# A change to a kernel

A Trainium2 kernel in Tile. Each change is traced through the code before it is run; then its result is given, and at the end why.

## The inputs

From the reference program:

~~~python
kernel_name = 'mk_conv_seq_d2_conv_nchw256_b52492'
def setup_inputs(seed: int = 0):
    np.random.seed(seed)
    _w = jnp.asarray
    def _rec_inputs():
        import jax
        import jax.numpy as jnp
        _gk = jax.random.key(seed)
        x = -0.0005207 + 1.001 * jax.random.normal(jax.random.fold_in(_gk, 1), (2, 256, 64, 64), jnp.float32)
        return x
    x = _rec_inputs()
    def _L0_conv_setup():
        import jax, jax.numpy as jnp
        import numpy as np
        C = 256
        NUM_HEADS = 4
        REDUCTION = 4
        RED = C // REDUCTION
        HEAD_DIM = RED // NUM_HEADS
        SCALE = HEAD_DIM ** (-0.5)
        LN_EPS = 1e-05
        key = jax.random.key(seed)
        ks = jax.random.split(key, 9)
        B, H, W = (2, 64, 64)
        x = jax.random.normal(ks[0], (B, C, H, W), dtype=jnp.float32)
        norm_w = jnp.ones((C,), jnp.float32)
        norm_b = jnp.zeros((C,), jnp.float32)
        qkv_w = jax.random.normal(ks[1], (3 * RED, C), jnp.float32) * C ** (-0.5)
        out_w = jax.random.normal(ks[2], (C, RED), jnp.float32) * RED ** (-0.5)
        conv1_w = jax.random.normal(ks[3], (C // 2, C), jnp.float32) * C ** (-0.5)
        conv1_b = jax.random.normal(ks[4], (C // 2,), jnp.float32) * 0.01
        conv2_w = jax.random.normal(ks[5], (1, C // 2), jnp.float32) * (C // 2) ** (-0.5)
        conv2_b = jax.random.normal(ks[6], (1,), jnp.float32) * 0.01
        gamma = jnp.ones((1,), jnp.float32) * 0.5
        return {'x': x, 'norm_w': norm_w, 'norm_b': norm_b, 'qkv_w': qkv_w, 'out_w': out_w, 'conv1_w': conv1_w, 'conv1_b': conv1_b, 'conv2_w': conv2_w, 'conv2_b': conv2_b, 'gamma': gamma}
    _L0_conv_all = _L0_conv_setup()
    _L0_conv_in = {k: v for k, v in _L0_conv_all.items() if k in ('norm_w', 'norm_b', 'qkv_w', 'out_w', 'conv1_w', 'conv1_b', 'conv2_w', 'conv2_b', 'gamma', )}
    del _L0_conv_all
    def _L1_conv_setup():
        import jax, jax.numpy as jnp
        import numpy as np
        HEADS = 4
        key = jax.random.key(seed)
        ks = jax.random.split(key, 5)
        return {'x': jax.random.normal(ks[0], (2, 256, 64, 64), dtype=jnp.float32), 'w_qkv': jax.random.normal(ks[1], (768, 256), dtype=jnp.float32) * 0.02, 'b_qkv': jax.random.normal(ks[2], (768,), dtype=jnp.float32) * 0.02, 'w_out': jax.random.normal(ks[3], (256, 256), dtype=jnp.float32) * 0.02, 'b_out': jax.random.normal(ks[4], (256,), dtype=jnp.float32) * 0.02}
    _L1_conv_all = _L1_conv_setup()
    _L1_conv_in = {k: v for k, v in _L1_conv_all.items() if k in ('w_qkv', 'b_qkv', 'w_out', 'b_out', )}
    del _L1_conv_all
    return {
        "x": x,
        "L0_conv_norm_w": _L0_conv_in["norm_w"],
        "L0_conv_norm_b": _L0_conv_in["norm_b"],
        "L0_conv_qkv_w": _L0_conv_in["qkv_w"],
        "L0_conv_out_w": _L0_conv_in["out_w"],
        "L0_conv_conv1_w": _L0_conv_in["conv1_w"],
        "L0_conv_conv1_b": _L0_conv_in["conv1_b"],
        "L0_conv_conv2_w": _L0_conv_in["conv2_w"],
        "L0_conv_conv2_b": _L0_conv_in["conv2_b"],
        "L0_conv_gamma": _L0_conv_in["gamma"],
        "L1_conv_w_qkv": _L1_conv_in["w_qkv"],
        "L1_conv_b_qkv": _L1_conv_in["b_qkv"],
        "L1_conv_w_out": _L1_conv_in["w_out"],
        "L1_conv_b_out": _L1_conv_in["b_out"],
    }
~~~

## The kernel

This version passes the check below. Parts that the changes do not touch are left out, as marked.

~~~python
from contextlib import ExitStack
import concourse.bass as bass
import concourse.tile as tile
from concourse import mybir
from concourse.masks import make_identity
from concourse._compat import with_exitstack
F32 = mybir.dt.float32
AF = mybir.ActivationFunctionType
ALU = mybir.AluOpType
AX = mybir.AxisListType
PSUM = bass.MemoryType.PSUM
P = 128
NB = 512
C = 256
CC = C // P
H = 4
D0 = 16
D1 = 64
PR = H // 2
LN_EPS = 1e-5
@with_exitstack
def conv_attention_kernel(
# ... lines 23 to 40 left out
):
    nc = tc.nc
    B, _, N = x.shape
    NJ = N // NB
    NM = N // P
    PB = NB // P
    const = ctx.enter_context(tc.tile_pool(name="const", bufs=1))
    dram = ctx.enter_context(tc.tile_pool(name="dram", bufs=1, space=bass.MemoryType.DRAM))
    small = ctx.enter_context(tc.tile_pool(name="small", bufs=2))
    own0 = ExitStack()
    const0 = own0.enter_context(tc.tile_pool(name="const0", bufs=1))
    res_pool = own0.enter_context(tc.tile_pool(name="res", bufs=2))
    l0 = own0.enter_context(tc.tile_pool(name="l0", bufs=1))
    l0w = own0.enter_context(tc.tile_pool(name="l0w", bufs=2))
    own_prep = ExitStack()
    xpool = own_prep.enter_context(tc.tile_pool(name="xpool", bufs=4))
    const_prep = own_prep.enter_context(tc.tile_pool(name="const_prep", bufs=1))
    q0 = [
        [dram.tile([P, NB], F32, tag=f"q0_{b}_{j}", name=f"q0_{b}_{j}") for j in range(NJ)]
        for b in range(B)
    ]
    dyn0 = [
        [dram.tile([1, NB], F32, tag=f"dyn0_{b}_{j}", name=f"dyn0_{b}_{j}") for j in range(NJ)]
        for b in range(B)
    ]
    sum0, fac0 = (
        [
            [dram.tile([H, NB], F32, tag=f"{s}_{b}_{j}", name=f"{s}_{b}_{j}") for j in range(NJ)]
# ... lines 69 to 72 left out
    x1 = [
        [dram.tile([C, NB], F32, tag=f"x1_{b}_{j}", name=f"x1_{b}_{j}") for j in range(NJ)]
        for b in range(B)
    ]
    att = [dram.tile([C, N], F32, tag=f"att_{b}", name=f"att_{b}") for b in range(B)]
    def load_x(b, j, pool=xpool, tag="x"):
        t = pool.tile([P, CC, NB], F32, tag=tag, name=f"{tag}_{b}_{j}")
        nc.sync.dma_start(
            out=t, in_=x[b, :, bass.ts(j, NB)].rearrange("(c p) n -> p c n", p=P)
        )
        return t
    xs = {(0, 0): load_x(0, 0)}
    def const_load(shape, src, name, pool=const):
        t = pool.tile(shape, F32, tag=name, name=name)
        nc.scalar.dma_start(out=t, in_=src)
        return t
# ... lines 89 to 98 left out
    c2rep = const_prep.tile([P, 32], F32, tag="c2rep", name="c2rep")
    mean_w = const_prep.tile([P, P], F32, tag="mean_w", name="mean_w")
    nc.gpsimd.memset(mean_w, 1.0 / C)
    eps = const.tile([P, 1], F32, tag="eps", name="eps")
    nc.gpsimd.memset(eps, LN_EPS)
    wpad = []
    for s in range(3):
        t = const_prep.tile([P, CC, P], F32, tag=f"wpad{s}", name=f"wpad{s}")
        nc.gpsimd.memset(t, 0.0)
        wpad.append(t)
    head_one = const.tile([P, 1], F32, tag="head_one", name="head_one")
    nc.gpsimd.memset(head_one, 0.0)
    spread = const0.tile([P, P], F32, tag="spread", name="spread")
# ... lines 112 to 115 left out
    ident = const.tile([P, P], F32, tag="ident", name="ident")
    make_identity(nc, ident)
    def fill_wpad():
        nc.vector.tensor_copy(c2rep, c2.to_broadcast([P, 32]))
        for s in range(3):
            for c in range(CC):
                nc.vector.tensor_copy(
                    wpad[s][:, c, :].rearrange("p (h e) -> p h e", e=32)[:, :, 1 : 1 + D0],
                    qkv_raw[:, c, s * H * D0 : (s + 1) * H * D0].rearrange(
                        "p (h d) -> p h d", d=D0
                    ),
                )
    negmax0 = []
    for i in range(2):
        t = const0.tile([P, PB, P], F32, tag=f"negmax0_{i}", name=f"negmax0_{i}")
        nc.gpsimd.memset(t, 0.0)
        negmax0.append(t)
    def later_load(t, src):
        nc.sync.dma_start(out=t, in_=src)
        return t
    def more_constants():
        gam = later_load(
            const.tile([P, 1], F32, tag="gam", name="gam"), gamma.partition_broadcast(P)
        )
        wo0 = const0.tile([P, C], F32, tag="wo0", name="wo0")
        nc.gpsimd.memset(wo0, 0.0)
        for h in range(H):
            later_load(
                wo0[32 * h + 1 : 32 * h + 1 + D0, :], out_wT[h * D0 : (h + 1) * D0, :]
            )
        return gam, wo0
    def layer1_constants():
        w1 = const.tile([P, CC, 3, C], F32, tag="w1", name="w1")
# ... lines 149 to 156 left out
        wo1 = later_load(
            const.tile([P, CC, C], F32, tag="wo1", name="wo1"), w_outT.rearrange(by_chunk, p=P)
        )
        b1 = const.tile([P, PR, 3], F32, tag="b1", name="b1")
# ... lines 161 to 165 left out
        b1v = later_load(
            const.tile([P, H, D1], F32, tag="b1v", name="b1v"),
            b_qkv_row.rearrange("(h t d) -> t h d", t=3, d=D1)[2].partition_broadcast(P),
        )
        bo1 = later_load(const.tile([P, CC], F32, tag="bo1", name="bo1"), b_out)
        ones = const.tile([P, D1], F32, tag="ones", name="ones")
        nc.gpsimd.memset(ones, 1.0)
        return w1, wo1, b1, b1v, bo1, ones
    seq = tc.keep_in_program_order
    extras = {}
    def at(t, place, step):
        extras.setdefault((t, place), []).append(step)
    def hung(t, place):
        for step in extras.pop((t, place), []):
            step()
# ... lines 181 to 185 left out
    with own0:
        prep = own_prep.enter_context(tc.tile_pool(name="prep", bufs=2))
        own_psum = ExitStack()
        psx = own_psum.enter_context(tc.tile_pool(name="psx", bufs=4, space=PSUM))
        psw = own_psum.enter_context(tc.tile_pool(name="psw", bufs=4, space=PSUM))
        banks = [psx]
        kTs = [l0.tile([P, N], F32, tag=f"kT{b}", name=f"kT_{b}") for b in range(B)]
        vs0 = [l0.tile([P, NM, P], F32, tag=f"v{b}", name=f"v_{b}") for b in range(B)]
        def clear_v(b):
            seq(nc.gpsimd.memset(vs0[b], 0.0))
            ones_at = vs0[b].rearrange("p m (h e) -> p m h e", e=32)[:, :, :, 0:1]
            seq(nc.gpsimd.memset(ones_at, 1.0))
        work, qs0, mxs, pts, avs, dyns, res, facts = {}, {}, {}, {}, {}, {}, {}, {}
        def bank(name):
            return banks[0].tile([P, NB], F32, tag="bank", name=name)
        def prep_bank(name):
            return psw.tile([P, NB], F32, tag="bank", name=name)
        def over_channels(ps, w, xt):
            for c in range(CC):
                seq(nc.tensor.matmul(
                    ps, w[:, c, :], xt[:, c, :], start=(c == 0), stop=(c == CC - 1)
                ))
            return ps
        def prep_load(b, j):
            if (b, j) not in xs:
                xs[b, j] = load_x(b, j)
        def prep_sum(b, j, engine=nc.gpsimd):
            x = xs[b, j]
            both = prep.tile([P, NB], F32, tag="both", name=f"both_{b}_{j}")
            seq(engine.tensor_tensor(both, x[:, 0, :], x[:, 1, :], ALU.add))
            work["both", b, j] = both
        def prep_mean(b, j):
            ps = prep_bank(f"mean_{b}_{j}")
            seq(nc.tensor.matmul(ps, mean_w, work.pop(("both", b, j)), start=True, stop=True))
            work["mean", b, j] = ps
        def prep_center(b, j):
            xc = prep.tile([P, CC, NB], F32, tag="xc", bufs=3, name=f"xc_{b}_{j}")
            sq = prep.tile([P, CC, NB], F32, tag="sq", bufs=1, name=f"sq_{b}_{j}")
            mean = work.pop(("mean", b, j))
            seq(nc.vector.tensor_tensor(
                xc, xs[b, j], mean.unsqueeze(1).to_broadcast([P, CC, NB]), ALU.subtract
            ))
            seq(nc.scalar.activation(sq, xc, AF.Square))
            squares = prep.tile([P, NB], F32, tag="squares", name=f"squares_{b}_{j}")
            seq(nc.gpsimd.tensor_tensor(squares, sq[:, 0, :], sq[:, 1, :], ALU.add))
            work["xc", b, j] = xc
            work["sq", b, j] = squares
        def prep_var(b, j):
            ps = prep_bank(f"var_{b}_{j}")
            sq = work.pop(("sq", b, j))
            seq(nc.tensor.matmul(ps, mean_w, sq, start=True, stop=True))
            work["var", b, j] = ps
        def prep_std(b, j):
            std = prep.tile([P, NB], F32, tag="std", name=f"std_{b}_{j}")
            seq(nc.scalar.activation(std, work.pop(("var", b, j)), AF.Sqrt, bias=eps))
            work["std", b, j] = std
        def prep_rstd(b, j, i):
            std = work["std", b, j]
            seq(nc.vector.reciprocal(std[:, bass.ts(i, P)], std[:, bass.ts(i, P)]))
        def prep_norm(b, j):
            xc = work["xc", b, j]
            std = work.pop(("std", b, j))
            seq(nc.gpsimd.tensor_tensor(
                xc, xc, std.unsqueeze(1).to_broadcast([P, CC, NB]), ALU.mult
            ))
            for c in range(CC):
                seq(nc.gpsimd.tensor_scalar(
                    xc[:, c, :], xc[:, c, :], nw[:, c : c + 1], nb[:, c : c + 1],
                    ALU.mult, ALU.add,
                ))
        def prep_product(b, j, s):
            ps = prep_bank(f"p{s}_{b}_{j}")
            work[s, b, j] = over_channels(ps, wpad[s], work["xc", b, j])
        def prep_keep(b, j, s):
# ... lines 260 to 265 left out
            if (b, j) == (0, 0):
                q = l0w.tile([P, NB], F32, tag="q", bufs=4, name=f"q_{b}_{j}")
                qs0[b, j] = q
            else:
                q = prep.tile([P, NB], F32, tag="qw", name=f"qw_{b}_{j}")
# ... lines 271 to 273 left out
        def prep_values(b, j):
            ps = prep_bank(f"vp_{b}_{j}")
            xc = work.pop(("xc", b, j))
            for i in range(PB):
                for c in range(CC):
                    seq(nc.tensor.matmul(
                        ps[:, bass.ts(i, P)], xc[:, c, bass.ts(i, P)], wpad[2][:, c, :],
                        start=(c == 0), stop=(c == CC - 1),
                    ))
            work["v", b, j] = ps
        def prep_keep_values(b, j):
            ps = work.pop(("v", b, j))
            seq(nc.scalar.copy(
                vs0[b][:, j * PB : (j + 1) * PB, :].rearrange(
                    "p i (h e) -> p i h e", e=32
                )[:, :, :, 1 : 1 + D0],
                ps.rearrange("p (i h e) -> p i h e", h=H, e=32)[:, :, :, 1 : 1 + D0],
            ))
        def prep_gate(b, j):
            work["d1", b, j] = over_channels(prep_bank(f"d1p_{b}_{j}"), c1, xs.pop((b, j)))
        def prep_keep_gate(b, j):
            d1 = prep.tile([P, NB], F32, tag="d1", bufs=5, name=f"d1_{b}_{j}")
            seq(nc.scalar.activation(d1, work["d1", b, j], AF.Relu, bias=c1b))
            work["d1", b, j] = d1
        def prep_dyn(four):
            ps = prep_bank("dynp_{}_{}".format(*four[0]))
            for i, u in enumerate(four):
                seq(nc.tensor.matmul(
                    ps[32 * i : 32 * i + 32, :], c2rep, work.pop(("d1", *u)),
                    start=True, stop=True,
                ))
            rows = prep.tile([P, NB], F32, tag="dyn", bufs=1, name="dynrows_{}_{}".format(*four[0]))
            seq(nc.scalar.activation(rows, ps, AF.Identity, bias=c2b))
            for i, (b, j) in enumerate(four):
                nc.sync.dma_start(out=dyn0[b][j], in_=rows[32 * i : 32 * i + 1, :])
        def load_q(u):
            b, j = u
            if u not in qs0:
                q = l0w.tile([P, NB], F32, tag="q", bufs=4, name=f"q_{b}_{j}")
                nc.sync.dma_start(out=q, in_=q0[b][j])
                qs0[u] = q
        def maxima(x, g):
            u = b, j = units0[x // NM]
            m, i = divmod(x % NM, PB)
            if u not in mxs:
                mxs[u] = small.tile([P, PB * H, NJ], F32, tag="mx0", name=f"mx0_{b}_{j}")
# ... lines 320 to 327 left out
        def fold(u):
            seq(nc.vector.tensor_reduce(
                negmax0[u[1] % 2].rearrange("p i (h e) -> p (i h) e", e=32)[:, :, 0],
                mxs.pop(u), AX.X, ALU.max, negate=True,
            ))
        def turn(u):
            ps = bank("nm0_{}_{}".format(*u))
            for i in range(PB):
                seq(nc.tensor.matmul(
                    ps[:, bass.ts(i, P)], negmax0[u[1] % 2][:, i, :], ident,
                    start=True, stop=True,
                ))
            work["turn"] = ps
        def shift_q(u):
            seq(nc.vector.tensor_add(qs0[u], qs0[u], work.pop("turn")))
        def weigh(t, g):
            u = b, j = units0[t // NM]
            m = t % NM
            pt = l0w.tile([P, 2, NB], F32, tag="p", bufs=4, name=f"p0_{b}_{j}_{m}_{g}")
            for k in range(2):
# ... lines 348 to 352 left out
                else:
                    ps = ps2.tile([P, NB], F32, tag="s", name=f"s0_{b}_{j}_{m}_{h}")
# ... lines 355 to 359 left out
        def gather(t, half):
# ... lines 361 to 363 left out
            if m == 0 and not half:
                avs[u] = psa.tile([P, NB], F32, tag="av", name=f"av0_{b}_{j}")
# ... lines 366 to 378 left out
            if m == NM - 1:
                a = l0w.tile([P, NB], F32, tag="avs", name=f"avs0_{b}_{j}")
                seq(nc.scalar.copy(a, avs[u]))
                avs[u] = a
        def load_residual(u):
            b, j = u
            res[u] = load_x(b, j, res_pool, "res")
            if u == units0[-1]:
                dyns[u] = l0w.tile([P, NB], F32, tag="dyn", bufs=1, name=f"dyn_{b}_{j}")
                nc.sync.dma_start(out=dyns[u], in_=dyn0[b][j].partition_broadcast(P))
                return
            dyns[u] = small.tile([P, NB // 32], F32, tag="dyn16", name=f"dyn_{b}_{j}")
# ... lines 391 to 396 left out
        def send_sums(u):
            b, j = u
            for h in range(H):
                nc.sync.dma_start(
                    out=sum0[b][j][h : h + 1, :], in_=avs[u][32 * h : 32 * h + 1, :]
                )
            f = small.tile([P, NB // 32], F32, tag="f16", name=f"f16_{b}_{j}")
            nc.sync.dma_start(out=f, in_=sum0[b][j].rearrange(by_row, c=NB // 32))
            facts[u] = f
        def factor(u):
# ... lines 407 to 411 left out
            f = l0w.tile([P, NB], F32, tag="f", bufs=1, name=f"f0_{b}_{j}")
# ... lines 413 to 418 left out
        def scale_all(u):
            seq(nc.gpsimd.tensor_tensor(avs[u], avs[u], facts.pop(u), ALU.mult))
        def sums(u):
            b, j = u
            ps = bank(f"sums0_{b}_{j}")
            seq(nc.tensor.matmul(ps, spread, avs[u], start=True, stop=True))
            f = l0w.tile([P, NB], F32, tag="f", bufs=1, name=f"f0_{b}_{j}")
            facts[u] = f, ps
        def keep_sums(u):
            f, ps = facts[u]
            seq(nc.scalar.copy(f, ps))
        def invert(u, i):
            f, _ = facts[u]
            seq(nc.vector.reciprocal(f[:, bass.ts(i, P)], f[:, bass.ts(i, P)]))
        def scale(u):
            f, _ = facts.pop(u)
            seq(nc.gpsimd.tensor_tensor(f, f, dyns.pop(u), ALU.mult))
            seq(nc.gpsimd.tensor_tensor(avs[u], avs[u], f, ALU.mult))
        def project(u, c):
            b, j = u
            ps = bank(f"o0_{b}_{j}_{c}")
            seq(nc.tensor.matmul(ps, wo0[:, bass.ts(c, P)], avs[u], start=True, stop=True))
            work["o", c] = ps
        def add_x(u, c):
            xt = res[u]
            seq(nc.vector.scalar_tensor_tensor(
                xt[:, c, :], work.pop(("o", c)), gam, xt[:, c, :], ALU.mult, ALU.add
            ))
        def finish(u):
            b, j = u
            avs.pop(u)
            xt = res.pop(u)
            seq(nc.scalar.activation(xt, xt, AF.Tanh, scale=0.5))
            seq(nc.gpsimd.tensor_scalar(xt, xt, 0.5, 0.5, ALU.mult, ALU.add))
            nc.sync.dma_start(out=x1[b][j].rearrange("(c p) n -> p c n", p=P), in_=xt)
# ... lines 454 to 477 left out
        for n in range(len(blocks) + 3):
            def block(k):
                return blocks[n - k] if 0 <= n - k < len(blocks) else None
            def first_maxima(i):
                x = 2 * (n - 3) + i
                if 0 <= x < NM:
                    for g in (1, 0):
                        maxima(x, g)
# ... lines 486 to 521 left out
            if old is not None:
                prep_values(*old)
                prep_keep_values(*old)
            if middle is not None and n % 4 == 0:
                prep_dyn(blocks[n - 4 : n])
            if block(-1) is not None:
                prep_sum(*block(-1))
        own_prep.close()
        own_psum.close()
        own_psum = ExitStack()
        ps1 = own_psum.enter_context(tc.tile_pool(name="ps1", bufs=4, space=PSUM))
        ps2 = own_psum.enter_context(tc.tile_pool(name="ps2", bufs=3, space=PSUM))
        psa = own_psum.enter_context(tc.tile_pool(name="psa", bufs=1, space=PSUM))
        banks[0] = ps1
        gam, wo0 = more_constants()
        w1, wo1, b1, b1v, bo1, ones = layer1_constants()
        l1o = own1.enter_context(tc.tile_pool(name="l1o", bufs=1, side="right"))
        l1x = own1.enter_context(tc.tile_pool(name="l1x", bufs=2, side="right"))
        small_bank = [bank]
        def misc(name):
            return small_bank[0](name)
        def fetch(key, src, tag="xb", bufs=3, pool=l1x):
            t = pool.tile([P, CC, NB], F32, tag=tag, bufs=bufs, name=f"{tag}_{key}")
            nc.sync.dma_start(out=t, in_=src.rearrange("(c p) n -> p c n", p=P))
            loaded[key] = t
        def project_in(ps, xt, g, t, c):
            seq(nc.tensor.matmul(
                ps, w1[:, c, t, bass.ts(g, P)], xt[:, c, :], start=(c == 0), stop=(c == CC - 1)
            ))
        def project_block(xt, g, t, name):
            ps = misc(name)
            for c in range(CC):
                project_in(ps, xt, g, t, c)
            return ps
        def keys(b, g, i, xt):
            k = l1o.tile([P, NB], F32, tag=f"k{i}", name=f"k1_{b}_{g}_{i}")
            ks[b, g, i] = k, project_block(xt, g, 1, f"k1p_{b}_{g}_{i}")
        def keep_keys(b, g, i):
            k, ps = ks[b, g, i]
            seq(nc.vector.tensor_scalar(k, ps, b1[:, g, 1:2], None, ALU.add))
            ks[b, g, i] = k
        def queries(u, xt):
            b, g, j = u
            q = l1x.tile([P, NB], F32, tag="q", name=f"q1_{b}_{g}_{j}")
            qs1[u] = q, project_block(xt, g, 0, f"q1p_{b}_{g}_{j}")
        def keep_queries(u):
            b, g, j = u
            q, ps = qs1[u]
            seq(nc.scalar.activation(q, ps, AF.Identity, bias=b1[:, g, 0:1]))
            qs1[u] = q
        def values_in(ps, xt, g, k):
            for c in range(CC):
                seq(nc.tensor.matmul(
                    ps[:, bass.ts(k, P)], xt[:, c, bass.ts(k, P)], w1[:, c, 2, bass.ts(g, P)],
                    start=(c == 0), stop=(c == CC - 1),
                ))
        def values(b, g, i, xt):
            ps = misc(f"v1p_{b}_{g}_{i}")
            for k in range(PB):
                values_in(ps, xt, g, k)
            vs[b, g, i] = ps
        def keep_values(b, g, i, copy):
            v = l1o.tile([P, PB, 2, D1], F32, tag=f"v{i}", name=f"v1_{b}_{g}_{i}")
            seq(copy(v.rearrange("p i h d -> p (i h d)"), vs[b, g, i]))
            vs[b, g, i] = v
# ... lines 587 to 605 left out
        for t in range(-LEAD0 + NM, max(t for t, _ in extras) + 1):
# ... lines 607 to 620 left out
            if 0 <= t - 1 < END0:
                gather(t - 1, None if whole else 1)
            hung(t, "end")
        assert not extras
        own_psum.close()
    units = [(b, g, j) for b in range(B) for g in range(PR) for j in range(NJ)]
    GS = NM // 2
    NG = NM // GS
    LAG = GS // 2 + 3
    US = NM // 2
    END = len(units) * US
    LATE = len(units) * NM - 2 * LAG
    with (
        tc.tile_pool(name="l1", bufs=2) as l1,
        tc.tile_pool(name="ring", bufs=2 * LAG + 4) as ring,
        tc.tile_pool(name="psp", bufs=2, space=PSUM) as psp,
        tc.tile_pool(name="psb", bufs=1, space=PSUM) as psb,
        tc.tile_pool(name="psv", bufs=1, space=PSUM) as psv,
        tc.tile_pool(name="psm", bufs=1, space=PSUM) as psm,
    ):
        small_bank[0] = lambda name: psm.tile([P, NB], F32, tag="misc", name=name)
        rmax, negs, rows_in, shifts, raws, accs = {}, {}, {}, {}, {}, {}
        avs1, srows, losts, joined, halves = {}, {}, {}, {}, {}
        rts = [None, None]
        outs = {}
        halves_of = {}
        kd, vd = (
            {
                (b, g, i): dram.tile(
                    [P, NB], F32, tag=f"{name}_{b}_{g}_{i}", name=f"{name}_{b}_{g}_{i}"
                )
                for b in range(B) for g in range(PR) for i in range(NJ) if (b, g) != (0, 0)
            }
            for name in ("kd", "vd")
        )
        neg1 = {
            (u, n): dram.tile([2, NB], F32, tag=f"neg_{u}_{n}", name=f"neg_{u[0]}{u[1]}{u[2]}_{n}")
            for u in units for n in range(NG)
        }
        sum1 = {
            u: dram.tile([NG * 2, NB], F32, tag="sum_{}_{}_{}".format(*u), name=f"sum_{u}")
            for u in units
        }
        first, begun, late = {}, set(), {}
        def quarter(ps, xt, w, q):
            c, cols = q % 2, bass.ts(q // 2, NB // 2)
            for k in range(2):
                r = slice(k * D1, (k + 1) * D1)
                seq(nc.tensor.matmul(
                    ps[r, cols], w[:, c, r], xt[:, c, cols], start=(c == 0), stop=(c == CC - 1),
                ))
        def next_keys(b, g, i, q):
            if q == 0:
                halves_of["k"] = misc(f"k1p_{b}_{g}_{i}")
            quarter(halves_of["k"], loaded["kv", b, g, i], w1[:, :, 1, bass.ts(g, P)], q)
        def store_keys(b, g, i):
            k = l1.tile([P, NB], F32, tag="kv", name=f"k1s_{b}_{g}_{i}")
            seq(nc.scalar.activation(
                k, halves_of.pop("k"), AF.Identity, bias=b1[:, g, 1:2]
            ))
            nc.sync.dma_start(out=kd[b, g, i], in_=k)
        def next_values(b, g, i, q):
            if q % 2 == 0:
                halves_of["vp"] = misc(f"v1p_{b}_{g}_{i}_{q}")
            ps, xt = halves_of["vp"], loaded["kv", b, g, i]
            for c in range(CC):
                for k in range(2):
                    r = slice(k * D1, (k + 1) * D1)
                    seq(nc.tensor.matmul(
                        ps[r, bass.ts(q, P)], xt[:, c, q * P + k * D1 : q * P + (k + 1) * D1],
                        w1[:, c, 2, bass.ts(g, P)], start=(c == 0), stop=(c == CC - 1),
                    ))
        def store_values(b, g, i, half):
            if half == 0:
                halves_of["v"] = l1.tile([P, NB], F32, tag="kv", name=f"v1s_{b}_{g}_{i}")
            v, cols = halves_of["v"], bass.ts(half, NB // 2)
            seq(nc.scalar.copy(v[:, cols], halves_of.pop("vp")[:, cols]))
            if half == 1:
                loaded.pop(("kv", b, g, i))
                nc.sync.dma_start(out=vd[b, g, i], in_=v)
        def load_keys(b, g, i):
            k = l1o.tile([P, NB], F32, tag=f"k{i}", name=f"k1_{b}_{g}_{i}")
            nc.sync.dma_start(out=k, in_=kd[b, g, i])
            ks[b, g, i] = k
        def load_values(b, g, i):
            v = l1o.tile([P, PB, 2, D1], F32, tag=f"v{i}", name=f"v1_{b}_{g}_{i}")
            nc.sync.dma_start(out=v.rearrange("p i h d -> p (i h d)"), in_=vd[b, g, i])
            vs[b, g, i] = v
        def next_queries(u, q):
            b, g, j = u
            if q == 0:
                qt = l1x.tile([P, NB], F32, tag="q", name=f"q1_{b}_{g}_{j}")
                qs1[u] = qt
            if q % 2 == 0:
                halves_of["q"] = misc(f"q1p_{b}_{g}_{j}_{q}")
            quarter(halves_of["q"], loaded["q", u], w1[:, :, 0, bass.ts(g, P)], q)
        def keep_next_queries(u, half):
            cols = bass.ts(half, NB // 2)
            seq(nc.scalar.activation(
                qs1[u][:, cols], halves_of.pop("q")[:, cols], AF.Identity,
                bias=b1[:, u[1], 0:1],
            ))
            if half == 1:
                loaded.pop(("q", u))
        def score(t):
            u = b, g, j = units[t // NM]
            m = t % NM
            if t < 2 * GS // 2 and t % 3 == 2:
                ps = psb.tile([P, 2, NB], F32, tag="shift", name=f"s1_{b}_{g}_{j}_{m}")
            else:
                ps = psp.tile([P, 2, NB], F32, tag="pair", name=f"s1_{b}_{g}_{j}_{m}")
# ... lines 732 to 738 left out
        def keep(t, ps):
            u = b, g, j = units[t // NM]
            m = t % NM
            raw = ring.tile([P, 2, NB], F32, tag="raw", name=f"raw_{b}_{g}_{j}_{m}")
            raws[t] = raw
            n = m // GS
            if m > 0:
                before = raws[t - 1] if m == 1 else rmax[u, (m - 1) // GS]
                if (u, n) not in rmax:
                    rmax[u, n] = l1.tile([P, 2, NB], F32, tag="rmax", name=f"rmax_{b}_{g}_{j}_{n}")
                seq(nc.vector.tensor_tensor(rmax[u, n], ps, before, ALU.max))
            seq(nc.scalar.copy(raw, ps))
        def turn_max(u, n, k):
            b, g, j = u
            if (u, n) == (units[-1], NG - 1):
                if k == 0:
                    late["turns"] = psp.tile([P, 2, NB], F32, tag="pair", name="last_turns")
# ... lines 756 to 763 left out
        def fold(u, n, k):
            b, g, j = u
            if k == 0:
                negs[u, n] = small.tile(
                    [P, 2, PB], F32, tag="negs", bufs=2 * NG, name=f"negs_{b}_{g}_{j}_{n}"
                )
                rows_in[u, n] = l1.tile(
# ... lines 771 to 781 left out
        def lose(u):
            b, g, j = u
            lost = small.tile([P, 2, PB], F32, tag="lost", name=f"lost_{b}_{g}_{j}")
            seq(nc.gpsimd.tensor_tensor(lost, negs.pop((u, 1)), negs.pop((u, 0)), ALU.subtract))
            losts[u] = lost
        def place_shift(u, n):
            b, g, j = u
            ps = psb.tile([P, 2, NB], F32, tag="shift", name=f"shift_{b}_{g}_{j}_{n}")
            row = rows_in.pop((u, n))
            seq(nc.scalar.copy(
                ps.rearrange("p k (a i m) -> p (k a) i m", m=P, i=2),
                row.rearrange("p k (a m i) -> p (k a) i m", m=P, i=2),
            ))
            shifts[u, n] = ps
        def shift(t):
            u = units[t // NM]
            seq(nc.vector.tensor_tensor(
                raws[t], raws[t], shifts[u, t % NM // GS], ALU.add
            ))
        def on_tensor(t):
            return t >= LATE and (t // 2 % 2 == 1 or t == 2 * END - 3)
        def weigh(t):
# ... lines 804 to 812 left out
            elif (u, n) not in accs:
                accs[u, n] = l1.tile(
# ... lines 815 to 819 left out
        def late_sums(of):
            if "sums" not in late:
                late["sums"] = psp.tile([P, 2, NB], F32, tag="pair", name="late_sums")
            t = of[1] if of[1] is not None else of[0]
            u, n = (units[t // NM], t % NM // GS) if t is not None else (units[-1], 0)
            for k in range(2):
                for i in range(2):
                    if of[i] is None and (i == 1 or n == 1 and t != 2 * END - 3):
                        continue
                    p = raws[of[i]] if of[i] is not None else accs[u, n]
                    r = D1 * i + 32 * k
                    seq(nc.tensor.matmul(
                        late["sums"][r : r + 32, n, :], ones[:, :32], p[:, k, :],
                        start=(n, r) not in begun, stop=True, skip_group_check=True,
                    ))
                    begun.add((n, r))
        def gather(t):
            u = b, g, j = units[t // NM]
            m = t % NM
            n = m // GS
            if m % GS == 0:
                avs1[u, n] = psv.tile([P, NB], F32, tag="av", name=f"av1_{b}_{g}_{j}_{n}")
            v = vs[b, g, m // PB]
            for k in range(2):
                seq(nc.tensor.matmul(
                    avs1[u, n][k * D1 : (k + 1) * D1, :], v[:, m % PB, k, :], raws[t][:, k, :],
                    start=(m % GS == 0), stop=(m % GS == GS - 1),
                ))
            if on_tensor(t) and t % 2 == 1 and t != 2 * END - 1:
                late_sums((t - 1, t) if on_tensor(t - 1) else (None, t))
            elif t == 2 * END - 2:
                late_sums((t, t + 1))
            raws.pop(t - 2, None)
            if m % GS == GS - 1:
                a = l1.tile([P, NB], F32, tag="avs", name=f"avs1_{b}_{g}_{j}_{n}")
                seq(nc.scalar.copy(a, avs1.pop((u, n))))
                avs1[u, n] = a
        def total(u):
            b, g, j = u
            srows[u] = misc(f"sum1_{b}_{g}_{j}")
            for n in range(NG):
                for k in range(2):
                    r = D1 * n + 32 * k
                    seq(nc.tensor.matmul(
                        srows[u][r : r + 32, :], ones[:, :32], accs[u, n][:, k, :],
                        start=True, stop=True,
                    ))
        def keep_total(u):
            b, g, j = u
            row = l1.tile([P, NB], F32, tag="kv", name=f"srow_{b}_{g}_{j}")
            seq(nc.scalar.copy(
                row.rearrange("p (a m i) -> p a i m", m=P, i=2),
                srows[u].rearrange("p (a i m) -> p a i m", m=P, i=2),
            ))
            for m in range(2 * NG):
                nc.sync.dma_start(out=sum1[u][m : m + 1, :], in_=row[32 * m : 32 * m + 1, :])
            s = small.tile([P, NG, 2, PB], F32, tag="sums1", name=f"sums1_{b}_{g}_{j}")
# ... lines 877 to 881 left out
            seq(nc.scalar.activation(losts[u], losts[u], AF.Exp, scale=D1**-0.5))
        def turned(a, name):
            ps = misc(name)
            for i in range(PB):
                seq(nc.tensor.transpose(ps[:, bass.ts(i, P)], a[:, bass.ts(i, P)], ident))
            return ps.rearrange("p (i k d) -> p k i d", k=2, d=D1)
        def last_lost(u):
            lose(u)
            seq(nc.scalar.activation(losts[u], losts[u], AF.Exp, scale=D1**-0.5))
        def keep_late(n):
            late["row"] = l1o.tile([P, NB], F32, tag=f"k{n}", name=f"late_row_{n}")
            seq(nc.scalar.copy(late["row"], late["sums"][:, n, :]))
        def turn_late(n):
            ps = late["turned"] = misc(f"late_turned_{n}")
            for i in range(PB):
                seq(nc.tensor.transpose(
                    ps[:, bass.ts(i, P)], late["row"][:, bass.ts(i, P)], ident
                ))
        def add_late(u, n):
            s = small.tile([P, 2, PB], F32, tag="late", name=f"late_{n}")
# ... lines 902 to 912 left out
        def weighted(f):
            return f.unsqueeze(3).to_broadcast([P, 2, PB, D1])
        def first_rows(u):
            r = late["rows"] = l1.tile([P, 2, PB, D1], F32, tag="rows", name="rows_last_0")
            seq(nc.vector.tensor_tensor(r, avs1.pop((u, 0)), weighted(losts[u]), ALU.mult))
        def last_rows(u):
            b, g, j = u
            r = l1.tile([P, 2, PB, D1], F32, tag="rows", name="rows_last_1")
            seq(nc.vector.tensor_tensor(r, avs1.pop((u, 1)), late["rows"], ALU.add))
# ... lines 922 to 924 left out
            for k in range(2):
                queue = (nc.sync, nc.scalar)[k]
                seq(nc.vector.tensor_tensor(r[:, k], r[:, k], f[:, k], ALU.mult))
                seq(nc.vector.tensor_tensor(r[:, k], r[:, k], bias[:, k], ALU.add))
                queue.dma_start(
                    out=to[2 * g + k, bass.ts(j, NB), :].rearrange("(i q) d -> q i d", q=P),
                    in_=r[:, k, :, :],
                )
                c, n = (2 * g + k) * D1 + j * NB // D1, NB // D1
                for i in range(NJ // 2):
                    queue.dma_start(
                        out=last_att[i][c % P : c % P + n, :, :].rearrange("p i n -> p (i n)"),
                        in_=att[b][c : c + n, bass.ts(i, 2 * NB)],
                    )
        def add_sums(u):
            s, lost = srows[u], losts[u]
            seq(nc.gpsimd.tensor_tensor(s[:, 0], s[:, 0], lost, ALU.mult))
            seq(nc.gpsimd.tensor_tensor(s[:, 1], s[:, 1], s[:, 0], ALU.add))
        def factors(u):
            b, g, j = u
            f = small.tile([P, NG, 2, PB], F32, tag="f1", name=f"f1_{b}_{g}_{j}")
            seq(nc.vector.reciprocal(f[:, 1], srows.pop(u)[:, 1]))
            seq(nc.gpsimd.tensor_tensor(f[:, 0], f[:, 1], losts.pop(u), ALU.mult))
            joined[u] = f
        def turn_sums(u, n):
            avs1[u, n] = turned(avs1[u, n], "turned_{}_{}_{}_{}".format(*u, n))
        def rows(u, n):
            b, g, j = u
            ps = avs1.pop((u, n))
            r = l1.tile([P, 2, PB, D1], F32, tag="rows", name=f"rows_{b}_{g}_{j}_{n}")
            seq(nc.vector.tensor_tensor(
                r, ps, joined[u][:, n].unsqueeze(3).to_broadcast([P, 2, PB, D1]), ALU.mult
            ))
            if n == 1:
                halves[u] = r
                bias = b1v[:, 2 * g : 2 * g + 2, :].unsqueeze(2).to_broadcast([P, 2, PB, D1])
                seq(nc.gpsimd.tensor_tensor(r, r, bias, ALU.add))
                return
            joined.pop(u)
            seq(nc.gpsimd.tensor_tensor(r, r, halves.pop(u), ALU.add))
            to = att[b].rearrange("(h q) (s d) -> h (q s) d", h=H, d=D1)
            for k in range(2):
                nc.sync.dma_start(
                    out=to[2 * g + k, bass.ts(j, NB), :].rearrange("(i q) d -> q i d", q=P),
                    in_=r[:, k, :, :],
                )
        def project_out(b, j, o, q):
            if q == 0 or o == 1 and q == 2:
                outs["ps"] = misc(f"o1_{b}_{j}_{o}_{q}")
            quarter(outs["ps"], loaded["ao", b, j], wo1[:, :, bass.ts(o, P)], q)
        def output(b, j, o, part):
            if part != 1:
                outs["y"] = l1.tile([P, NB], F32, tag="kv", name=f"y1_{b}_{j}_{o}")
            y, cols = outs["y"], slice(0, NB) if part == 2 else bass.ts(part, NB // 2)
            seq(nc.scalar.activation(
                y[:, cols], outs.pop("ps")[:, cols], AF.Identity, bias=bo1[:, o : o + 1]
            ))
            if part == 0:
                return
            xt = loaded["xo", b, j]
            seq(nc.gpsimd.tensor_tensor(xt[:, o, :], xt[:, o, :], y, ALU.add))
# ... lines 986 to 989 left out
        def fetch_output(b, j):
            fetch(("xo", b, j), x1[b][j], "xo", 1, l1)
            fetch(("ao", b, j), att[b][:, bass.ts(j, NB)], "ao", 1, l1)
        for n, u in enumerate(units):
# ... lines 994 to 1001 left out
            if n < len(units) - NJ:
# ... lines 1003 to 1008 left out
                for i, step in enumerate((t0 + 8, t0 + 11)):
                    at(step, "start", lambda to=to, i=i: store_values(*to, i))
                t1 = (n // NJ * NJ + NJ - 1) * US
                at(t1 + 2 * j + 2, "start", lambda to=to: load_keys(*to))
                at(t1 + 2 * j + 3 + LAG, "start", lambda to=to: load_values(*to))
            for k in range(NG):
                t1 = t0 + (k + 1) * GS // 2
                places = ("early", "early" if (u, k) == (units[-1], NG - 1) else "late")
                for i, place in enumerate(places):
                    at(t1, place, lambda u=u, k=k, i=i: turn_max(u, k, i))
                    at(t1, f"{place} end", lambda u=u, k=k, i=i: fold(u, k, i))
                at(t1 + 2, "end", lambda u=u, k=k: place_shift(u, k))
            t1 = t0 + US + GS // 2
            if u != units[-1]:
                at(t1 + 4, "late", lambda u=u: total(u))
                at(t1 + 5, "start", lambda u=u: keep_total(u))
                at(t1 + 1, "late", lambda u=u: lose(u))
                at(t1 + 7, "late end", lambda u=u: add_sums(u))
                at(t1 + 8, "end", lambda u=u: factors(u))
                for place, k in (("early", 1), ("late", 0)):
                    at(t1 + 9, place, lambda u=u, k=k: turn_sums(u, k))
                    at(t1 + 9, f"{place} end", lambda u=u, k=k: rows(u, k))
            else:
                at(END + 1, "late", lambda u=u: last_lost(u))
                at(END + 4, "early", lambda u=u: late_sums((None, None)))
                at(END + 4, "early end", lambda u=u: keep_late(0))
                at(END + 5, "early", lambda u=u: turn_late(0))
                at(END + 5, "early end", lambda u=u: add_late(u, 0))
                at(END + 6, "early", lambda u=u: turn_sums(u, 0))
                at(END + 6, "early end", lambda u=u: first_rows(u))
                at(END + LAG, "late", lambda u=u: turn_late(1))
                at(END + LAG, "late", lambda u=u: add_late(u, 1))
                at(END + LAG, "late", lambda u=u: turn_sums(u, 1))
                at(END + LAG, "late", lambda u=u: last_rows(u))
            if n >= len(units) - NJ:
                b0 = B - 2
                at(t0 - 1, "start", lambda b0=b0, j=j: fetch_output(b0, j))
# ... lines 1046 to 1053 left out
        EARLY = 3
        def fetch_last(i, pool, tag, bufs=1):
            t = pool.tile([P, CC, NB], F32, tag=tag, bufs=bufs, name=f"x_last_{i}")
            nc.sync.dma_start(out=t, in_=x1[B - 1][i].rearrange("(c p) n -> p c n", p=P))
            last_x[i] = t
        def fetch_first_half(i, pool, tag, bufs=1):
            t = pool.tile([P, NB], F32, tag=tag, bufs=bufs, name=f"att_first_{i}")
            nc.sync.dma_start(out=t, in_=att[B - 1][:P, bass.ts(i, NB)])
            first_half[i] = t
        def fetch_second_half(i):
            t = ring.tile([P, 2, NB], F32, tag="raw", name=f"att_last_{i}")
            for k in range(2):
                r, n = k * D1, D1 - NB // D1
                nc.sync.dma_start(
                    out=t[r : r + n, :, :].rearrange("p i n -> p (i n)"),
                    in_=att[B - 1][P + r : P + r + n, bass.ts(i, 2 * NB)],
                )
            last_att[i] = t
        def last_half(j, c, banks):
            a = first_half[j] if c == 0 else last_att[j // 2][:, j % 2, :]
            held = j in last_ps
            for o in range(CC):
                seq(nc.tensor.matmul(
                    banks[o], wo1[:, c, bass.ts(o, P)], a,
                    start=not held, stop=(c == 1), skip_group_check=True,
                ))
        def add_half(j, banks, bias):
            for o in range(CC):
                x = last_x[j][:, o, :]
                if bias:
                    seq(nc.vector.scalar_tensor_tensor(
                        x, banks[o], bo1[:, o : o + 1], x, ALU.add, ALU.add
                    ))
                else:
                    seq(nc.vector.tensor_tensor(x, banks[o], x, ALU.add))
        def bank_pair(name, of="pair"):
            if of == "singles":
                return (
                    psv.tile([P, NB], F32, tag="av", name=f"{name}_0"), misc(f"{name}_1")
                )
            t = (psb if of == "shift" else psp).tile([P, 2, NB], F32, tag=of, name=name)
            return t[:, 0, :], t[:, 1, :]
        def whole_half(j, c, of="pair"):
            ps = bank_pair(f"o1_{c}_{j}", of)
            last_half(j, c, ps)
            add_half(j, ps, c == 0)
        for i in range(3):
            at(END - 11 + 2 * i, "start", lambda i=i: fetch_last(i, l1x, "xb", 3))
        at(END - 5, "start", lambda: fetch_last(3, l1, "xo"))
        at(END - 3, "start", lambda: fetch_last(4, l1, "ao"))
        at(END - 10, "start", lambda: fetch_first_half(2, l1x, "q", 2))
        for i in range(2):
            at(END - 2, "start", lambda i=i: fetch_first_half(i, l1, "kv", 2))
        for i in range(NJ // 2):
            at(END + 3 + i // 2, "start", lambda i=i: fetch_second_half(i))
        for i in range(EARLY, NJ):
            at(END + 5, "start", lambda i=i: fetch_first_half(i, l1o, f"k{i}"))
        for i in range(5, NJ):
            at(END + 5 + (i - 5) // 2, "start", lambda i=i: fetch_last(i, ring, "raw", None))
        FILL = {(END, "early end"): 0, (END + 1, "early"): 1, (END + 2, "early"): 2}
        for (t, place), j in FILL.items():
            at(t, place, lambda j=j: whole_half(j, 0))
        for t in range(max(t for t, _ in extras) + 1):
            inside, behind = 0 <= t < END, 0 <= t - LAG < END
            pair = (2 * t, 2 * t + 1)
            scores = [score(c) for c in pair] if inside else []
            if 0 <= t - LAG - 1 < END:
                weigh(pair[1] - 2 * LAG - 2)
            hung(t, "start")
            hung(t, "early")
            if inside:
                keep(pair[0], scores[0])
            if behind:
                shift(pair[0] - 2 * LAG)
                weigh(pair[0] - 2 * LAG)
            hung(t, "early end")
            if inside:
                keep(pair[1], scores[1])
# ... lines 1132 to 1160 left out
def kernel(**inputs):
# ... lines 1162 to 1165 left out
    b, c, hh, ww = a["x"].shape
    def columns(v, rows):
        return v.reshape(-1, rows).T
    laid = {
# ... lines 1170 to 1187 left out
    for name, v in laid.items():
        v = np.ascontiguousarray(v)
        arrays[f"in_{name}_dram"] = v
        args.append(
            nc.dram_tensor(
# ... lines 1193 to 1195 left out
    args.append(
        nc.dram_tensor("out_0_dram", (b, c, hh * ww), F32, kind="ExternalOutput").ap()
# ... lines 1198 to 1203 left out
~~~

## The check

Each version is built for the chip and then run in the instruction-level simulator with its race detector on. The run must end, and the outputs must be finite and agree with the reference within bounds. A version can fail by a data race, a semaphore race, a deadlock, NaN or inf, wrong values, a read of memory that it has not written, or a refusal by the build. The simulator fills memory that was never written with NaN and refuses most reads of bytes that still belong to an earlier tile. Tile gives a tile its slot at its first write; tiles of one tag take their slots in the order in which the code first writes them, while other ready work may be reordered; a deadlock over slots is found when the kernel is built.

## Change 1, to the kernel above

~~~diff
--- before.py
+++ after.py
@@ -540,7 +540,7 @@
         small_bank = [bank]
         def misc(name):
             return small_bank[0](name)
-        def fetch(key, src, tag="xb", bufs=3, pool=l1x):
+        def fetch(key, src, tag="xb", bufs=2, pool=l1x):
             t = pool.tile([P, CC, NB], F32, tag=tag, bufs=bufs, name=f"{tag}_{key}")
             nc.sync.dma_start(out=t, in_=src.rearrange("(c p) n -> p c n", p=P))
             loaded[key] = t
@@ -640,7 +640,7 @@
     ):
         small_bank[0] = lambda name: psm.tile([P, NB], F32, tag="misc", name=name)
         rmax, negs, rows_in, shifts, raws, accs = {}, {}, {}, {}, {}, {}
-        avs1, srows, losts, joined, halves = {}, {}, {}, {}, {}
+        avs1, srows, losts, joined = {}, {}, {}, {}
         rts = [None, None]
         outs = {}
         halves_of = {}
@@ -659,6 +659,10 @@
         }
         sum1 = {
             u: dram.tile([NG * 2, NB], F32, tag="sum_{}_{}_{}".format(*u), name=f"sum_{u}")
+            for u in units
+        }
+        fac1 = {
+            u: dram.tile([NG * 2, NB], F32, tag="fac_{}_{}_{}".format(*u), name=f"fac_{u}")
             for u in units
         }
         first, begun, late = {}, set(), {}
@@ -851,7 +855,7 @@
                 late_sums((t, t + 1))
             raws.pop(t - 2, None)
             if m % GS == GS - 1:
-                a = l1.tile([P, NB], F32, tag="avs", name=f"avs1_{b}_{g}_{j}_{n}")
+                a = l1.tile([P, NB], F32, tag="avs", bufs=3, name=f"avs1_{b}_{g}_{j}_{n}")
                 seq(nc.scalar.copy(a, avs1.pop((u, n))))
                 avs1[u, n] = a
         def total(u):
@@ -945,23 +949,39 @@
             f = small.tile([P, NG, 2, PB], F32, tag="f1", name=f"f1_{b}_{g}_{j}")
             seq(nc.vector.reciprocal(f[:, 1], srows.pop(u)[:, 1]))
             seq(nc.gpsimd.tensor_tensor(f[:, 0], f[:, 1], losts.pop(u), ALU.mult))
-            joined[u] = f
+            nc.sync.dma_start(
+                out=fac1[u].rearrange("m (a p i) -> p (m a) i", p=P, i=2),
+                in_=f.rearrange("p n k (a i) -> p (n k a) i", i=2),
+            )
+            joined[u] = []
+            for n in range(NG):
+                pool, tag = (l1o, f"k{2 + 5 * n}") if u == units[-2] else (l1, "kv")
+                row = pool.tile([P, NB], F32, tag=tag, name=f"facs_{b}_{g}_{j}_{n}")
+                for k in range(2):
+                    m = 2 * n + k
+                    nc.sync.dma_start(
+                        out=row[k * D1 : (k + 1) * D1, :],
+                        in_=fac1[u][m : m + 1, :].partition_broadcast(D1),
+                    )
+                joined[u].append(row)
+        def weight(u, n):
+            a = avs1[u, n].rearrange("p (a i m) -> p a i m", m=P, i=2)
+            f = joined[u][n].rearrange("p (a m i) -> p a i m", m=P, i=2)
+            seq(nc.gpsimd.tensor_tensor(a, a, f, ALU.mult))
+        def join(u):
+            joined.pop(u)
+            a = avs1.pop((u, 0))
+            seq(nc.gpsimd.tensor_tensor(a, a, avs1.pop((u, 1)), ALU.add))
+            seq(nc.gpsimd.tensor_scalar(a, a, b1[:, u[1], 2:3], None, ALU.add))
+            avs1[u] = a
+        def turn_rows(u):
+            avs1[u] = turned(avs1[u], "turned_{}_{}_{}".format(*u))
         def turn_sums(u, n):
             avs1[u, n] = turned(avs1[u, n], "turned_{}_{}_{}_{}".format(*u, n))
-        def rows(u, n):
+        def rows(u):
             b, g, j = u
-            ps = avs1.pop((u, n))
-            r = l1.tile([P, 2, PB, D1], F32, tag="rows", name=f"rows_{b}_{g}_{j}_{n}")
-            seq(nc.vector.tensor_tensor(
-                r, ps, joined[u][:, n].unsqueeze(3).to_broadcast([P, 2, PB, D1]), ALU.mult
-            ))
-            if n == 1:
-                halves[u] = r
-                bias = b1v[:, 2 * g : 2 * g + 2, :].unsqueeze(2).to_broadcast([P, 2, PB, D1])
-                seq(nc.gpsimd.tensor_tensor(r, r, bias, ALU.add))
-                return
-            joined.pop(u)
-            seq(nc.gpsimd.tensor_tensor(r, r, halves.pop(u), ALU.add))
+            r = l1.tile([P, 2, PB, D1], F32, tag="rows", name=f"rows_{b}_{g}_{j}")
+            seq(nc.scalar.copy(r, avs1.pop(u)))
             to = att[b].rearrange("(h q) (s d) -> h (q s) d", h=H, d=D1)
             for k in range(2):
                 nc.sync.dma_start(
@@ -1025,9 +1045,11 @@
                 at(t1 + 1, "late", lambda u=u: lose(u))
                 at(t1 + 7, "late end", lambda u=u: add_sums(u))
                 at(t1 + 8, "end", lambda u=u: factors(u))
-                for place, k in (("early", 1), ("late", 0)):
-                    at(t1 + 9, place, lambda u=u, k=k: turn_sums(u, k))
-                    at(t1 + 9, f"{place} end", lambda u=u, k=k: rows(u, k))
+                for k in range(NG):
+                    at(t1 + 11, ("early end", "late end")[k], lambda u=u, k=k: weight(u, k))
+                at(t1 + 12, "early end", lambda u=u: join(u))
+                at(t1 + 14, "early", lambda u=u: turn_rows(u))
+                at(t1 + 14, "early end", lambda u=u: rows(u))
             else:
                 at(END + 1, "late", lambda u=u: last_lost(u))
                 at(END + 4, "early", lambda u=u: late_sums((None, None)))
@@ -1097,19 +1119,19 @@
             ps = bank_pair(f"o1_{c}_{j}", of)
             last_half(j, c, ps)
             add_half(j, ps, c == 0)
-        for i in range(3):
-            at(END - 11 + 2 * i, "start", lambda i=i: fetch_last(i, l1x, "xb", 3))
-        at(END - 5, "start", lambda: fetch_last(3, l1, "xo"))
-        at(END - 3, "start", lambda: fetch_last(4, l1, "ao"))
+        for i in range(2):
+            at(END - 5 + 3 * i, "start", lambda i=i: fetch_last(i, l1x, "xb", 2))
+        at(END - 4, "start", lambda: fetch_last(2, l1, "xo"))
+        at(END - 3, "start", lambda: fetch_last(3, l1, "ao"))
         at(END - 10, "start", lambda: fetch_first_half(2, l1x, "q", 2))
         for i in range(2):
             at(END - 2, "start", lambda i=i: fetch_first_half(i, l1, "kv", 2))
         for i in range(NJ // 2):
-            at(END + 3 + i // 2, "start", lambda i=i: fetch_second_half(i))
+            at(END + 7 + i // 2, "start", lambda i=i: fetch_second_half(i))
         for i in range(EARLY, NJ):
             at(END + 5, "start", lambda i=i: fetch_first_half(i, l1o, f"k{i}"))
-        for i in range(5, NJ):
-            at(END + 5 + (i - 5) // 2, "start", lambda i=i: fetch_last(i, ring, "raw", None))
+        for i in range(4, NJ):
+            at(END + 5 + (i - 4) // 2, "start", lambda i=i: fetch_last(i, ring, "raw", None))
         FILL = {(END, "early end"): 0, (END + 1, "early"): 1, (END + 2, "early"): 2}
         for (t, place), j in FILL.items():
             at(t, place, lambda j=j: whole_half(j, 0))
~~~

### Trace

1. The diff, hunk by hunk.
 - `fetch`: tag `xb` in `l1x` goes from 3 slots to 2.
 - `halves` goes away.
 - `fac1` adds one DRAM tile [4, 512] per unit.
 - `gather`: tag `avs` gets `bufs=3`.
 - `factors`: `f` goes to DRAM and comes back as two rows [128, 512], in `kv`, or in `k2`/`k7` of `l1o` for `units[-2]`.
 - New: `weight`, `join`, `turn_rows`. `rows` becomes a ScalarE copy of a PSUM view.
 - Schedule: `weight` at t1+11, `join` at t1+12, `turn_rows` and `rows` at t1+14.
 - Tail: `fetch_last` and `fetch_second_half` move, and one more x block uses the ring.

2. Numbers. NJ=8, NM=32, PB=4, GS=16, NG=2, LAG=11, US=16, 32 units, END=512. For a unit, t1 = t0+24. Unit 0: factors at step 32, weights at 35, join at 36, turn and rows at 38. Unit 15 (t0=240): 272, 275, 276, 278. Unit 30 (t0=480): factors at 512=END, weights at END+3, join at END+4, turn and rows at END+6. Unit 31 keeps the old path.

3. Do the factors land on the right query? `f[p,n,k,(a i)]` belongs to query (2a+i)*128+p. The store sends it to row m=2n+k, column 256a+2p+i. Both sides are [128, 8, 2], and m stride 512 merges with a stride 256. `weight` reads column 256a+2m+i against accumulator column 256a+128i+m. Example a=1, i=0, p=5: stored at 266, read at 266, applied to query 261 = 2*128+5. They match. Rows 2n and 2n+1 go to partitions 0-63 and 64-127, the two heads that `gather` writes with `k * D1`.

4. Is every byte of `f` written? `f[:, 1]` comes from the reciprocal, `f[:, 0]` from the GpSimd product, both before the DMA. The two broadcasts cover all 128 partitions of `row`. `dyn0[b][j].partition_broadcast(P)` already has the same [1, 512] source form. Write and read of `fac1` are dependent accesses of one tracked DRAM tile; the Trainium skill's page on DMA asks for the first DMA's completion semaphore before the second, and that tracking supplies the wait.

5. Is the sum unchanged? Before: av0*f0 + av1*f1 + bias after transposition. Now the same before it, with `b1[:, u[1], 2:3]` as a per-partition bias. Queries use column 0 and keys column 1 of the same tile in the same partition layout (k d). Is column 2 loaded? The loading lines are left out. The tile is declared with three columns, so nothing printed shows it missing. `turned` returns [P, 2, 4, 64], the shape of `r`.

6. Engine rules. `weight` and `join` run on GpSimd over `avs`, `row` and `b1`, all SBUF. `rows` reads PSUM on ScalarE and writes SBUF, which is allowed. Each GpSimd core works on its own 16 partitions, and these ops never cross partitions.

7. Do three `avs` slots suffice? By the lag, each half's last gather falls near t0+19 and t0+27 (the calls in the second loop are left out). A0 takes slot 0 at 19, A1 slot 1 at 27, B0 slot 2 at 35. B1 arrives near 43; A1 is freed by `join` at 36 and A0 by the transposes at 38. C0 near 51 takes the other freed slot. At the end, unit 31 needs slots near END+3 and END+11, both available. Two slots would have stalled B0; three do not.

8. Does `kv` deadlock? The two rows occupy both slots from phase 0 "end" to phase 3 "late end", modulo 16. Printed users: `store_values` at phases 8 and 11, `keep_total` at 13. The steps of `store_keys` and `output` are left out. For unit 30, `fetch_first_half` fills `kv` at END-2, which is why the rows go to `k2` and `k7`. Scores last read the k tiles at END-1, before the DMA at END "end". `k7` is read by `weight` at END+3, and `fetch_first_half(7)` takes it at END+5; `keep_late` takes only k0 and k1.

9. Is the single `misc` bank held at phase 6? `turn_rows` at "early" clears at "early end". Key and value quarters occupy `misc` somewhere around there; their steps are left out. The value store at phase 8 start needs its first two quarters before it. If a value quarter opened before phase 6 early, TensorE would deadlock. No printed line places one there; this remains open.

10. At END+6 "early" two steps use `misc`: `turn_rows` of unit 30, then `turn_sums(u, 0)` of unit 31, while `rows` comes at "early end". Can the second transposes block the copy that frees the first? TensorE waits in the second set. ScalarE next does the `weigh` of chunk 1014, whose score and shift are older, then the `rows` copy, which needs only the first set. Neither depends on the second set, so the engines' own dependencies form no cycle. The copy releases the bank, then `first_rows` reads the second. A cycle would arise only if `keep_in_program_order` ordered different engines against each other, and its definition is not printed.

11. Is `att` written before it is read? Unit 30 stores channels 48..55 of heads 2 and 3 at END+6 early end. `fetch_second_half` reads 56 channels per head and now starts at END+7, with the rest at END+8. `last_rows` needs `last_att` at END+11. The END+5 reads touch only heads 0 and 1, finished long before.

12. Tail x blocks. `last_x` 0, 1, 2 arrive at END-5, END-2, END-4; FILL uses them at END, END+1, END+2. Block 3 comes at END-3; 4 and 5 at END+5; 6 and 7 at END+6, none later than first halves 3 to 7 by more than a step. Ring tiles at the tail are 8 instead of 7, against 26 slots that are emptying by two per step. `xo` is taken one step later than before.

13. Are two `xb` slots enough? A kv block lives until phase 11 at the latest and a query block is another user; the fetch steps are partly left out. `fetch_last` uses the same count 2, after the last query block. Space: `xb` gives back 4 KiB per partition, `avs` takes 2 KiB.

14. Weighing. No printed line gives wrong data or an unwritten read. The riskiest access is the shared `misc` bank at END+6, closed by `seq(nc.scalar.copy(r, avs1.pop(u)))`, which depends only on the first transposes. A slot deadlock in `misc` or `kv` through unseen steps is the leading alternative. The forecast is a pass.

Verdict before the run: it passes the check (chance of passing: 66 in 100).

### Result

The version passed the check.

## Why change 1 passed

A near version was refused by the build:

~~~text
ValueError: I-20333: Engine Pool is invalid for TensorScalarPtr instruction. Must be DVE. A scalar_tensor_tensor runs only on the Vector engine (DVE), and the compiler refuses the program. Use nc.vector.scalar_tensor_tensor
  line 1148, in conv_attention_kernel: hung(t, "early end")
  line 180, in hung: step()
  line 1047, in <lambda>: at(t1 + 12, "early end", lambda u=u: join(u))
  line 970, in join: seq(nc.gpsimd.scalar_tensor_tensor(
~~~

From that version to this one (the hunks that bear on the fault; 3 others are left out):

~~~diff
--- before.py
+++ after.py
@@ -954,21 +954,24 @@
                 in_=f.rearrange("p n k (a i) -> p (n k a) i", i=2),
             )
-            row = l1.tile([P, NG, NB], F32, tag="facs", bufs=1, name=f"facs_{b}_{g}_{j}")
-            for k in range(2):
-                nc.sync.dma_start(
-                    out=row[k * D1 : (k + 1) * D1, :, :],
-                    in_=fac1[u].rearrange("(n k) q -> k n q", k=2)[k].partition_broadcast(D1),
-                )
-            joined[u] = row
+            joined[u] = []
+            for n in range(NG):
+                pool, tag = (l1o, f"k{2 + 5 * n}") if u == units[-2] else (l1, "kv")
+                row = pool.tile([P, NB], F32, tag=tag, name=f"facs_{b}_{g}_{j}_{n}")
+                for k in range(2):
+                    m = 2 * n + k
+                    nc.sync.dma_start(
+                        out=row[k * D1 : (k + 1) * D1, :],
+                        in_=fac1[u][m : m + 1, :].partition_broadcast(D1),
+                    )
+                joined[u].append(row)
         def weight(u, n):
             a = avs1[u, n].rearrange("p (a i m) -> p a i m", m=P, i=2)
-            f = joined[u][:, n, :].rearrange("p (a m i) -> p a i m", m=P, i=2)
+            f = joined[u][n].rearrange("p (a m i) -> p a i m", m=P, i=2)
             seq(nc.gpsimd.tensor_tensor(a, a, f, ALU.mult))
         def join(u):
             joined.pop(u)
             a = avs1.pop((u, 0))
-            seq(nc.gpsimd.scalar_tensor_tensor(
-                a, a, b1[:, u[1], 2:3], avs1.pop((u, 1)), ALU.add, ALU.add
-            ))
+            seq(nc.gpsimd.tensor_tensor(a, a, avs1.pop((u, 1)), ALU.add))
+            seq(nc.gpsimd.tensor_scalar(a, a, b1[:, u[1], 2:3], None, ALU.add))
             avs1[u] = a
         def turn_rows(u):
~~~

The spot easiest to break was `join`, which adds two halves and a per-partition bias on GpSimd. The near version did it in one instruction, `nc.gpsimd.scalar_tensor_tensor(a, a, b1[:, u[1], 2:3], ...)`. The build refused that: "Engine Pool is invalid for TensorScalarPtr instruction. Must be DVE." The rule that decides comes from the message: that instruction runs only on the Vector engine.

This version writes `nc.gpsimd.tensor_tensor(a, a, avs1.pop((u, 1)), ALU.add)` and then `nc.gpsimd.tensor_scalar(a, a, b1[:, u[1], 2:3], None, ALU.add)`. Both forms already stand on GpSimd in the passing kernel: `prep_sum` uses the first, and `prep_norm` uses the second with per-partition operands. All operands are in SBUF, as the GPSIMD page requires.

The near version also kept a single `facs` tile. The build stopped at `join`, so whether that tile would have passed was not tested. In this version `factors` puts its two rows in `kv`, or in `k2` and `k7` for `units[-2]`. `fetch_second_half` starts at END + 7, after `rows` of unit 30 stores at END + 6.

On a chip. No chip run of this version is shown, and a pass in the simulator leaves that open.

The trace in hindsight. The forecast was right. One detail of step 10 is false: the shift of chunk 1014 is not older than the transposes. `shift(pair[0] - 2 * LAG)` comes after `hung(t, "early")` in the same step END + 6. It does not read their results, so the step's conclusion stands. The numbers recount: factors of unit 0 at step 32, `join` at 36, `rows` at 38; chunk 1014 at END + 6; 8 ring tiles against 7; column 266 meeting query 261. Steps 3, 7, 8, 10 and 11 carried the verdict. Step 6 checked memories and partitions but never asked whether GpSimd takes each opcode, which is what decided the near version. Steps 5, 7, 8, 9 and 13 rested in part on left-out lines, and step 10 on the unprinted definition of `keep_in_program_order`. The result settles that column 2 of `b1` serves, that `misc` and `kv` do not deadlock, and that two `xb` slots suffice in the build.

To carry over. When a change moves an add with a per-partition bias to GpSimd, check the opcode itself against the engine as well as the operand memories: `scalar_tensor_tensor` is refused there, while `tensor_tensor` followed by `tensor_scalar` builds.
